# A change to a kernel

A Trainium2 kernel in raw Bass. Each change is traced through the code before it is run; then its result is given, and at the end why.

## The inputs

The reference program's inputs, by name, type and shape:

~~~text
x: float32 [1250, 512]
src: int32 [20000]
dst: int32 [20000]
L0_gnn_W1: float32 [512, 1024]
L0_gnn_b1: float32 [1024]
L0_gnn_W2: float32 [1024, 512]
L0_gnn_b2: float32 [512]
L0_mix_w_qkv: float32 [1536, 512]
L0_mix_w_out: float32 [512, 512]
L0_mix_b_out: float32 [512]
L0_ffn_w_gating: float32 [512, 6]
L0_ffn_gamma: float32 [512]
L0_ffn_w1: float32 [6, 512, 256]
L0_ffn_w2: float32 [6, 256, 512]
~~~

## The kernel

This version passes the check below. Parts that the changes do not touch are left out, as marked.

~~~python
import concourse.bass as bass
from concourse import mybir
from contextlib import ExitStack, contextmanager
class Steps:
    def __init__(self, eng, sem):
        self.eng, self.sem, self.n, self.i, self.per = eng, sem, 0, None, 0
    def mark(self, ins):
        ins.then_inc(self.sem, 1)
        self.n += 1
    def wait(self):
        self.eng.wait_ge(self.sem, self.n if self.i is None else self.i * self.per + self.n)
    def link(self, ins):
        self.mark(ins)
        self.wait()
    @contextmanager
    def loop(self, count, per):
        base = self.n
# ... lines 18 to 23 left out
def gps_layer_kernel(nc, x_d, src_d, dst_d, dstt_d, W1_d, b1_d, W2_d, b2_d, wqkv_d, wout_d, bout_d, wg_d, gamma_d,
                     w1_d, w2_d, out_d, slots_d, yslots_d):
    fp32, fp16, i32, i16 = mybir.dt.float32, mybir.dt.float16, mybir.dt.int32, mybir.dt.int16
    ALU, ACT, AX = mybir.AluOpType, mybir.ActivationFunctionType, mybir.AxisListType
    ds = bass.ds
    N, D = x_d.shape
    H = W1_d.shape[1]
    EX, HE = w1_d.shape[0], w1_d.shape[2]
    B = 125
# ... lines 33 to 38 stand in the diff
    WC = NB * W
    TT = 4
    R = 4
    CH = [(0, 417), (417, 417), (834, 416)]
    P2 = NB // 2
    S6 = 64.0
# ... lines 45 to 50 left out
    BIG = 12582912.0
    EXACT = 2048.0
# ... lines 53 to 55 left out
    base = 16512
    PP = base
    Q = PP + 50048
    RR = Q + 57344
    S = RR + 20480
    T = S + 20480
    WO = T + 20480
    X = WO + 8192
    MI = X + 20480
    at = [MI]
    def sb(name, shape, dt, off):
        return nc.alloc_sbuf_tensor_at(name, shape, dt, offset=off)
    def misc(name, shape, dt):
        n = mybir.dt.size(dt) if hasattr(mybir.dt, "size") else {fp32: 4, i32: 4, fp16: 2, i16: 2}[dt]
        for s in shape[1:]:
            n *= s
        off = at[0]
        at[0] += (n + 31) // 32 * 32
        assert at[0] <= 229368, name
        return sb(name, shape, dt, off)
    xnT = sb("xnT", [128, KC, 2, N], fp16, PP)
    wqkv = sb("wqkv", [128, KC, 2, 3 * D], fp16, PP + 20032)
    Chi = sb("Chi", [B, NB, N], fp16, PP)
    Clo = sb("Clo", [B, NB, N], fp16, PP + 25024)
    oneb = sb("oneb", [B, ET * B], fp16, Q)
# ... lines 81 to 84 left out
    sel = sb("sel", [2 * KC, KC, 128], fp32, Q + 42048)
    rc8 = sb("rc8", [2 * KC, N], fp32, T + 8192)
    W1s = sb("W1s", [128, KC, 2, H], fp16, Q)
# ... lines 88 to 94 stand in the diff
    hThi = sb("hThi", [128, HC, N], fp16, RR)
    xe = sb("xe", [B, NB, 2, D], fp16, RR)
    wqst = sb("wqst", [128, KC, 3 * D], fp32, S)
    kv = sb("kv", [B, 2, 2, 2, D], fp16, S + 24576)
    xnt = sb("xnt", [B, 2, D], fp32, S + 32768)
    xhl = sb("xhl", [B, 2, 2, D], fp16, S + 36864)
    wost = sb("wost", [128, KC, D], fp32, S)
# ... lines 102 to 110 stand in the diff
    ex = sb("ex", [128, 2, 512], fp32, WO)
    kf = sb("kf", [B, 2, D], fp32, WO + 4096)
# ... lines 113 to 115 left out
    xv = sb("xv", [B, NB, D], fp32, X)
    xg = sb("xg", [B, NB, 2, D], fp16, X)
# ... lines 118 to 125 left out
    colb = misc("colb", [B, B], i16)
    idh = misc("idh", [128, 128], fp16)
    idf = misc("idf", [128, 128], fp32)
    onf = misc("onf", [B, 128], fp32)
    onh = misc("onh", [B, 128], fp16)
    zeh = misc("zeh", [B, 128], fp16)
# ... lines 132 to 134 left out
    srb = misc("srb", [B, ET], fp32)
    b64 = misc("b64", [128, HC], fp32)
    bcur = misc("bcur", [128, 2], fp32)
    large = misc("large", [B, 1], fp16)
    dmax = misc("dmax", [B, 1], fp32)
    code = misc("code", [B, NB, EX], fp32)
    tnum = misc("tnum", [B, EX, NB], fp32)
    oh16 = misc("oh16", [B, NB * EX], fp16)
    bia = misc("bia", [B, D], fp32)
# ... lines 144 to 152 left out
    tab = misc("tab", [1, 128], i32)
    flg = misc("flg", [1, 4], i32)
    st = misc("st", [B, NB, 6], fp32)
# ... lines 156 to 161 stand in the diff
    sm = misc("sm", [B, 2, 24], fp32)
    lg = misc("lg", [B, NB, EX], fp32)
# ... lines 164 to 168 left out
    i_de = sb("i_de", [B, ET], i32, PP + 46720 + 1024)
# ... lines 170 to 177 left out
    f_e = sb("f_e", [NW, 8], fp32, E0 + 3200)
    f_tri = sb("f_tri", [NW, NW + 7], fp32, E0 + 3264)
    f_s = sb("f_s", [B, 3, ET], fp32, E0 + 3584)
    rt = sb("rt", [B, 16, NB, EX], fp32, WO)
    bank = [nc.alloc_psum_tensor(f"bank{b}", [128, 512], fp32) for b in range(8)]
# ... lines 183 to 186 left out
    def claim(stage, counts, signalled=True):
        for b, n in counts.items():
            first[stage, b], told[stage, b] = uses[b], signals[b]
            uses[b] += n
            signals[b] += n * signalled
# ... lines 192 to 208 stand in the diff
    claim("l2", {0: P2, 1: P2})
    claim("xmT", {2: P2, 3: P2})
# ... lines 211 to 216 left out
    with ctx:
        def sem(name):
            return ctx.enter_context(nc.semaphore(name))
        full = [sem(f"bank{b}_written") for b in range(8)]
        free = [sem(f"bank{b}_read") for b in range(8)]
        def can_write(pe, stage, b, k=0):
            pe.wait_ge(free[b], first[stage, b] + k)
        def is_full(eng, stage, b, k=0):
            eng.wait_ge(full[b], k + (told[stage, b] + 1))
        def was_read(eng, stage, b, k=0):
            eng.wait_ge(free[b], k + (first[stage, b] + 1))
        x_in = [sem("x_in0"), sem("x_in1")]
        dt_in, de_in, se_in = sem("dst_tiles_in"), sem("dst_in"), sem("src_in")
        wq_in = [sem(f"wqkv_in{c}") for c in range(KC)]
        small_in, wo_in, bia_in = sem("small_in"), sem("wout_in"), sem("bias_in")
# ... lines 232 to 237 stand in the diff
        xn_ready, xhi_ready, xlo_ready = ([sem(f"{n}{u}") for u in range(2)] for n in ("xn", "xn_hi", "xn_lo"))
        wqhi, wqlo = sem("wqkv_hi"), sem("wqkv_lo")
        dsteps, asteps, psteps = sem("vector_step"), sem("scalar_step"), sem("gpsimd_step")
        ranges, counts = sem("tile_ranges"), sem("window_counts")
        kf_ready, khi, klo, vhi = ([sem(f"{n}{u}") for u in range(2)] for n in ("kf", "k_hi", "k_lo", "v_hi"))
        ctx_used = [sem("kv_used0"), sem("kv_used1")]
        onehots = sem("source_onehots")
        eq_free = [sem("exp_q_used0"), sem("exp_q_used1")]
# ... lines 246 to 254 stand in the diff
        h2hi = [sem("h2_hi0"), sem("h2_hi1")]
        gms = sem("gamma_scaled")
# ... lines 257 to 267 left out
        hid_h, hid_l = ([sem(f"{n}{u}") for u in range(2)] for n in ("hid_hi", "hid_lo"))
        y_out = [sem("y_out0"), sem("y_out1")]
        fin, stored = sem("final"), sem("stored")
        block = ctx.enter_context(nc.Block())
# ... lines 272 to 283 stand in the diff
                sp.dma_start(wqst[:, c, :], wq[:, c, :]).then_inc(wq_in[c], 16)
            sp.dma_start(wgs[:, :, :], wg_d.rearrange("(c p) e -> p c e", p=128)).then_inc(small_in, 16)
            sp.dma_start(b1s[:, :], b1_d).then_inc(small_in, 16)
            sp.dma_start(gam[:, :], gamma_d).then_inc(small_in, 16)
            sp.wait_ge(zrow_r, 1)
# ... lines 289 to 324 left out
            for h in range(2):
                sp.wait_ge(fin, 5 * h + 5)
                for a, b in HALVES:
                    sp.dma_start(oh[a:b, 5 * h:5 * h + 5, :], acc[a:b, 5 * h:5 * h + 5, :]).then_inc(stored, 16)
            sp.wait_ge(stored, 64)
# ... lines 330 to 335 stand in the diff
            for t in (onf, onh, tri, mbd, sel):
                pool.memset(t[:, :, :] if t is sel else t[:, :], 1.0).then_inc(cst0, 1)
            pool.memset(f_tri[:, :], 1.0).then_inc(cst0, 1)
            pool.iota(colv[:, :, :], [[B, NB], [-1, W]], base=0, channel_multiplier=0).then_inc(consts, 1)
            pool.iota(posw[:, :], [[W, NW]], base=0, channel_multiplier=0,
                      allow_small_or_imprecise_dtypes=True).then_inc(consts, 1)
# ... lines 342 to 348 stand in the diff
                      allow_small_or_imprecise_dtypes=True).then_inc(consts, 1)
            pool.iota(tix[:, 0:2], [[80, 2]], base=1, channel_multiplier=1,
                      allow_small_or_imprecise_dtypes=True).then_inc(consts, 1)
            pool.iota(tix[:, 2:4], [[-80, 2]], base=256, channel_multiplier=-1,
                      allow_small_or_imprecise_dtypes=True).then_inc(consts, 1)
# ... lines 354 to 365 left out
            pool.affine_select(out=v, in_=v, compare_op=ALU.is_ge, fill=0.0, base=-DH,
                               pattern=[[0, DH]], channel_multiplier=1).then_inc(consts, 1)
            pool.affine_select(out=sel[:, :, :], in_=sel[:, :, :], compare_op=ALU.is_ge, fill=0.0, base=0,
                               pattern=[[128, KC], [1, 128]], channel_multiplier=-DH).then_inc(sel_half, 1)
            pool.wait_ge(sel_half, 1)
            pool.affine_select(out=sel[:, :, :], in_=sel[:, :, :], compare_op=ALU.is_ge, fill=0.0, base=DH - 1,
                               pattern=[[-128, KC], [-1, 128]], channel_multiplier=DH).then_inc(consts, 1)
            b2row = b2_d.rearrange("(a n) -> a n", a=1).to_broadcast([B, D])
# ... lines 374 to 391 stand in the diff
                    o = n * KC * 2 * HE
                    w = w1s[:, o:o + KC * 2 * HE].rearrange("p (c h n) -> p c h n", c=KC, h=2)
# ... lines 394 to 415 left out
        def _(pe):
            for b in range(8):
                pe.sem_inc(full[b], 1)
                pe.sem_inc(free[b], 1)
            for u in range(2):
                pe.sem_inc(ctx_used[u], 1)
            def split_mm(out, lhs, rhs, start, stop, **kw):
# ... lines 423 to 429 stand in the diff
                    pe.wait_ge(xlo_ready[u], k + 2)
                    can_write(pe, "xT", u, k)
# ... lines 432 to 435 left out
                    last.then_inc(full[u], 1)
# ... lines 437 to 450 left out
            def ctx_block(k, u):
# ... lines 452 to 455 left out
                for p in range(KC):
                    cols = slice(128 * p, 128 * p + 128)
                    split_mm(bank[4][:, cols], lambda h: kv[:, u, 1, h, cols], lambda h: kv[:, u, 0, h, cols],
                             False, False, skip_group_check=True)
                    for h in range(2):
# ... lines 461 to 467 stand in the diff
            pe.wait_ge(ranges, 1)
            for n in range(4):
                last = pe.transpose(bank[7][0:NW, 80 * n:80 * n + 80],
# ... lines 471 to 485 stand in the diff
                    can_write(pe, "q", b, k)
                    for c in range(KC):
                        last = split_mm(bank[b][:, 0:n], lambda p: wqkv[:, c, p, ds(k * 256 + u * 128, 128)],
# ... lines 489 to 494 stand in the diff
                          skip_group_check=True).then_inc(full[b], 1)
            q_rows(0, 1)
# ... lines 497 to 499 left out
            for m in range(2):
                pe.wait_ge(eq_free[m], 7)
            for b, (a, m) in enumerate(CH):
                can_write(pe, "heads", b)
                for p in range(KC):
# ... lines 505 to 510 stand in the diff
            pe.wait_ge(cxlo, 1)
            for p in range(KC):
                b = 4 + p % 2
# ... lines 514 to 519 stand in the diff
                        was_read(pe, "heads", n)
                    can_write(pe, "den", b, p // 2)
# ... lines 522 to 528 stand in the diff
                    s0 = pe.value_load(tab[0:1, ds(w, 1)], min_val=0, max_val=NW * ET)
                s1 = pe.value_load(tab[0:1, ds(w + 1, 1)], min_val=0, max_val=NW * ET)
# ... lines 531 to 536 left out
                with pe.Fori(s0, s1) as n:
                    t = ((n - s0) * TT + b0).with_bounds(min_val=0, max_val=ET - TT)
                    pe.wait_ge(keyed, n + 1)
                    ones, dests = oneb[:, ds(t * B, TT * B)], ring[:, ds((n % R) * (TT * WC), TT * WC)]
# ... lines 541 to 545 left out
                pe.matmul(bank[b][0:B, 0:1], zeh[0:B, 0:B], zeh[0:B, 0:1], start=False, stop=True,
                          skip_group_check=True).then_inc(full[b], 1)
                return s1
            def mix(a, k, u):
# ... lines 550 to 559 left out
            with pe.Fori(0, P2) as k:
                s = None
                for j in range(JW):
                    s = window(k, j, s)
                    if j in (1, 3):
# ... lines 565 to 596 stand in the diff
                        can_write(pe, "l1", b, k)
                        cols = ds(k * 256 + u * 128, 128)
                        for s in range(NB - 1):
# ... lines 600 to 605 stand in the diff
                                    pe.matmul(bank[b][:, 0:n], xg[:, s, h, cols], Clo[:, s, a:a + n],
                                              start=False, stop=False)
# ... lines 608 to 610 left out
                        last.then_inc(full[b], 1)
# ... lines 612 to 729 left out
        def _(act):
# ... lines 731 to 747 left out
            def k_block(k, u):
# ... lines 749 to 751 left out
                act.activation(kf[:, u, :], bank[2 * u][0:B, :], ACT.Relu, scale=UN).then_inc(free[2 * u], 1)
                is_full(act, "kv", 2 * u + 1, k)
                act.wait_ge(ctx_used[u], k + 1)
                act.activation(kv[:, u, 1, 0, :], bank[2 * u + 1][0:B, :], ACT.Copy, scale=1.0 / S6)\
                    .then_inc(vhi[u], 1)
                act.wait_ge(kf_ready[u], k + 1)
                act.activation(kv[:, u, 0, 0, :], kf[:, u, :], ACT.Copy, scale=S6).then_inc(khi[u], 1)
# ... lines 759 to 764 stand in the diff
                for m in range(6):
                    (a, n), b = CH[m % 3], SETS[m // 3][m % 3]
                    is_full(act, "q", b, k)
                    act.wait_ge(eq_free[m % 2], k * 3 + (m // 2 + 1))
                    act.activation(ex[:, m % 2, 0:n], bank[b][:, 0:n], ACT.Exp, scale=UN * QS)
                    act.activation(qf[:, ds(k * 2 + m // 3, 1), a:a + n],
                                   bank[b][:, 0:n].rearrange("p (a n) -> p a n", a=1), ACT.Relu, scale=UN * QS)\
                        .then_inc(free[b], 1)
            act.wait_ge(wo_in, 16)
            for u in range(2):
                act.wait_ge(eq_free[u], 7)
            act.activation(wom[:, :, 0, :], wost[:, :, :], ACT.Copy, scale=S6).then_inc(wohi, 1)
            was_read(act, "ctx", 4)
            act.activation(cxs[:, :, 0, :], cxt[:, :, :], ACT.Copy).then_inc(cxhi, 1)
# ... lines 779 to 784 stand in the diff
                    act.activation(qq[:, p, 0, a:a + m], qf[:, p, a:a + m], ACT.Copy).then_inc(qhi, 1)
            with act.Fori(0, P2) as k:
                for j, b in enumerate(WB):
# ... lines 788 to 804 stand in the diff
            with act.Fori(0, 2) as k:
# ... lines 806 to 907 left out
        @block.vector
# ... lines 909 to 917 stand in the diff
                V.mark(last)
# ... lines 919 to 923 left out
            dve.reciprocal(rc[:, :], rc[:, :]).then_inc(rc1, 1)
            dve.wait_ge(rs1, 1)
            V.link(dve.tensor_scalar(rs64[:, :], rs[:, :], S6, None, ALU.mult))
            with dve.Fori(0, P2) as k:
                for u in range(2):
                    i = k * 2 + u
                    dve.wait_ge(xlo_ready[u], k + 1)
                    dve.tensor_scalar(xnt[:, u, :], xv[:, ds(i, 1), :].rearrange("p a n -> p (a n)"),
                                      mv[:, ds(i, 1), 0], rs64[:, ds(i, 1)],
                                      ALU.subtract, ALU.mult).then_inc(xn_ready[u], 1)
                for u in range(2):
                    dve.wait_ge(xhi_ready[u], k + 1)
                    dve.wait_ge(full[u], k + told["xT", u])
                    dve.tensor_tensor(xhl[:, u, 1, :], xnt[:, u, :], xhl[:, u, 0, :], ALU.subtract)\
                        .then_inc(xlo_ready[u], 1)
            for c in range(KC):
# ... lines 940 to 952 stand in the diff
            V.link(dve.tensor_copy(f_dt[:, :, :], i_dt[:, :, :]))
            V.mark(dve.tensor_reduce(f_mm[:, 0, :], f_dt[:, :, :], AX.X, ALU.min))
# ... lines 955 to 957 left out
            for r in range(2):
                V.mark(dve.tensor_scalar(f_in[:, 2, r, :], iow[:, :], f_mm[:, 1, r:r + 1], None, ALU.is_le))
                for q in range(2):
                    V.mark(dve.tensor_scalar(f_in[:, q, r, :], iow[:, :], f_mm[:, 0, r:r + 1],
                                             tix[:, 2 * q + r:2 * q + r + 1], ALU.is_ge, ALU.mult))
# ... lines 963 to 972 stand in the diff
            V.link(dve.tensor_tensor(f_e[:, 3:4], f_e[:, 5:6], f_e[:, 6:7], ALU.min))
            V.link(dve.tensor_tensor(f_e[:, 4:5], f_e[:, 4:5], f_e[:, 3:4], ALU.subtract))
            V.link(dve.tensor_scalar(f_e[:, 4:5], f_e[:, 4:5], 1.0 / TT, 0.5 - 0.5 / TT, ALU.mult, ALU.add))
# ... lines 976 to 984 stand in the diff
                    .then_inc(kf_ready[u], 1)
                dve.wait_ge(vhi[u], k + 1)
                dve.scalar_tensor_tensor(kv[:, u, 1, 1, :], bank[2 * u + 1][0:B, :], 1.0 / S6, kv[:, u, 1, 0, :],
                                         ALU.mult, ALU.subtract).then_inc(free[2 * u + 1], 1)
                dve.wait_ge(khi[u], k + 1)
                dve.scalar_tensor_tensor(kv[:, u, 0, 1, :], kf[:, u, :], S6, kv[:, u, 0, 0, :],
                                         ALU.mult, ALU.subtract).then_inc(klo[u], 1)
# ... lines 992 to 1002 stand in the diff
                last = dve.scalar_tensor_tensor(cxt[:, p, :], bank[4][:, 128 * p:128 * p + 128], CXS, mbd[:, :],
                                                ALU.mult, ALU.mult)
            last.then_inc(free[4], 1)
            V.link(dve.memset(ksum[:, :, :], 0.0))
            for p in range(KC):
# ... lines 1008 to 1013 stand in the diff
                    was_read(dve, "q", b, k)
                    q = qf[:, ds(k * 2 + m // 3, 1), a:a + n].rearrange("p a n -> p (a n)")
                    dve.scalar_tensor_tensor(q, ex[:, m % 2, 0:n], 1.0, q, ALU.min, ALU.add)\
                        .then_inc(eq_free[m % 2], 1)
# ... lines 1018 to 1021 left out
            dve.tensor_tensor(cxs[:, :, 1, :], cxt[:, :, :], cxs[:, :, 0, :], ALU.subtract).then_inc(cxlo, 1)
            for b, (a, m) in enumerate(CH):
# ... lines 1024 to 1029 stand in the diff
                dve.scalar_tensor_tensor(wom[:, p, 1, :], bank[b][:, :], 1.0 / 16, wom[:, p, 0, :],
                                         ALU.mult, ALU.subtract).then_inc(free[b], 1)
            for p in range(KC):
                for n, ((a, m), b) in enumerate(zip(CH, SETS[p % 2])):
                    is_full(dve, "den", b, p // 2)
                    dve.tensor_tensor(qf[:, p, a:a + m], qf[:, p, a:a + m], bank[b][:, 0:m], ALU.mult)\
                        .then_inc(qn_ready, 1)
# ... lines 1037 to 1043 stand in the diff
                w = k * JW + j
                if j == 0:
# ... lines 1046 to 1048 left out
                dve.wait_ge(full[WB[j - 2]], k + (told["win", WB[j - 2]] + (j >= 2)))
# ... lines 1050 to 1052 left out
                with dve.Fori(s0, s1) as n:
                    t = ((n - s0) * TT + b0).with_bounds(min_val=0, max_val=ET - TT)
                    dve.wait_ge(slots_free, n + 1)
                    keys, dests = key[:, ds(t, TT)], ring[:, ds((n % R) * (TT * WC), TT * WC)]
                    for v in range(TT):
                        last = dve.tensor_scalar(dests[:, v * WC:v * WC + WC],
                                                 colw[:, :, :].rearrange("p a n -> p (a n)"),
                                                 keys[:, v:v + 1], negw[:, ds(w, 1)], ALU.subtract, ALU.is_equal)
                    last.then_inc(keyed, 1)
# ... lines 1062 to 1070 stand in the diff
                dve.scalar_tensor_tensor(acc[:, i, :], bank[4 + u][0:B, :].rearrange("p (a n) -> p a n", a=1),
                                         2.0 ** -20, xv[:, i, :], ALU.mult, ALU.add).then_inc(free[4 + u], 1)
            def windows(k, first):
                s = None
                for j in range(JW):
# ... lines 1076 to 1078 left out
                    elif not first:
                        counts_low(k - 1, JW + j - 2)
                    if j == 3:
# ... lines 1082 to 1123 stand in the diff
                is_full(dve, "l1", b, k)
                dve.wait_ge(y_l[m % 2], k * 3 + (m // 2 + 1))
                dve.tensor_tensor(ftmp[:, m % 2, 0:n], bank[b][:, 0:n], dbc[:, a:a + n], ALU.mult)\
                    .then_inc(free[b], 1)
# ... lines 1128 to 1294 left out
~~~

## The check

Each version is built for the chip and then run in the instruction-level simulator with its race detector on. The run must end, and the outputs must be finite and agree with the reference within bounds. A version can fail by a data race, a semaphore race, a deadlock, NaN or inf, wrong values, a read of memory that it has not written, or a refusal by the build. The simulator fills memory that was never written with NaN and refuses most reads of bytes that still belong to an earlier tile.

## Change 1, to the kernel above

~~~diff
--- before.py
+++ after.py
@@ -33,6 +33,7 @@
     NB = N // B
     KC, HC, EC = D // 128, H // 128, HE // 128
     ET = src_d.shape[1]
+    EB = ET // NB
     W = 50
     NW = N // W
     JW = 2 * B // W
@@ -88,7 +89,7 @@
     W2s = sb("W2s", [128, HC, 2, D], fp16, Q + 16384)
     gstage = sb("gstage", [128, 3, 1024], fp32, Q + 32768)
     hTlo = sb("hTlo", [128, HC, N], fp16, Q + 32768)
-    ftmp = sb("ftmp", [128, 2, 512], fp32, Q + 52800)
+    ftmp = sb("ftmp", [128, 2, 512], fp32, WO)
     w1s = sb("w1s", [128, EX * KC * 2 * HE], fp16, Q)
     w2s = sb("w2s", [128, EX * EC * 2 * D], fp16, Q + 24576)
     qf = sb("qf", [128, KC, N], fp32, RR)
@@ -102,9 +103,13 @@
     cxt = sb("cxt", [128, KC, 128], fp32, T)
     cxs = sb("cxs", [128, KC, 2, 128], fp16, T + 2048)
     qq = sb("qq", [128, KC, 2, N], fp16, S)
-    dbc = sb("dbc", [128, N], fp32, RR)
-    diag = sb("diag", [B, NB, B], fp32, S)
-    xgt = sb("xgt", [B, 2, D], fp32, S + 8192)
+    dbc = sb("dbc", [128, N], fp32, Q + 51456)
+    diag = sb("diag", [B, NB, B], fp32, T + 13312)
+    xgt = sb("xgt", [B, 2, D], fp32, Q + 46208)
+    doh = sb("doh", [B, 2, EB * B], fp16, RR)
+    boh = sb("boh", [B, ET, NB], fp16, Q + 46208)
+    drb = sb("drb", [B, ET], fp32, Q + 49408)
+    dbl = sb("dbl", [B, ET], fp32, Q + 50048)
     y1T = sb("y1T", [128, KC, 2, N], fp16, S)
     est = sb("est", [128, 5, 1024], fp32, S)
     acc = sb("acc", [B, NB, D], fp32, T)
@@ -156,6 +161,9 @@
     mv = misc("mv", [B, NB, 2], fp32)
     rs = misc("rs", [B, NB], fp32)
     rs64 = misc("rs64", [B, NB], fp32)
+    rsg = misc("rsg", [B, NB], fp32)
+    degc = misc("degc", [B, NB], fp32)
+    mark = misc("mark", [B, 1], fp32)
     dinv = misc("dinv", [B, NB], fp32)
     dv64 = misc("dv64", [B, NB], fp32)
     rc = misc("rc", [B, NB], fp32)
@@ -192,17 +200,18 @@
     WB = [0, 1, 2, 3, 6]
     SETS = [(0, 1, 2), (3, 6, 7)]
     claim("xT", {0: P2, 1: P2})
-    claim("rng", {7: 1, 6: 1})
+    claim("deg", {6: 1})
+    claim("rng", {7: 2})
     claim("kv", {0: P2, 1: P2, 2: P2, 3: P2})
     claim("ctx", {4: 1, 5: 1})
     claim("q", {b: 2 for s in SETS for b in s})
     claim("heads", {0: 1, 1: 1, 2: 1})
     claim("M", {4: 2, 5: 2})
+    claim("large", {6: 1})
+    claim("dbc", {3: 1, 7: 1, 6: 1})
     claim("den", {b: 2 for s in SETS for b in s})
     claim("win", {b: P2 for b in WB})
     claim("mix", {4: P2, 5: P2})
-    claim("deg", {7: 1, 5: 1})
-    claim("dbc", {0: 1, 1: 1, 2: 1})
     claim("l1", {b: 2 for s in SETS for b in s})
     claim("w1", {b: 4 for s in SETS for b in s})
     claim("w2", {4: P2, 5: P2})
@@ -232,6 +241,7 @@
         g_in = [sem(f"gcn_weight_in{b}") for b in range(3)]
         e_in = [sem(f"expert_in{b}") for b in range(5)]
         consts = sem("constants")
+        consts0 = sem("first_constants")
         cst0, sel_half = sem("constants_cleared"), sem("heads_one_sided")
         bias_added = sem("bias_added")
         rc1, rs1 = sem("var_reciprocal"), sem("rstd")
@@ -246,9 +256,11 @@
         wohi, wolo = sem("wout_hi"), sem("wout_lo")
         cxhi, cxlo = sem("context_hi"), sem("context_lo")
         mhi, qn_ready, qhi = sem("M_hi"), sem("q_scaled"), sem("q_hi")
+        rsg_r = sem("rstd_by_degree")
+        dst_keys = sem("dst_blocks_known")
         looped, keyed, slots_free, chi = sem("window_loops"), sem("tile_keyed"), sem("ring_slots"), sem("counts_hi")
         deg_rc, dinv_r, diag_r, ind_r = (sem(n) for n in ("deg_reciprocal", "dinv", "diag", "large"))
-        xg_t, xg_h, xg_l = ([sem(f"{n}{u}") for u in range(2)] for n in ("xg_t", "xg_hi", "xg_lo"))
+        xg_t, xg_h, xg_l = sem("xg_t"), sem("xg_hi"), sem("xg_lo")
         ghi, glo = sem("gcn_weight_hi"), sem("gcn_weight_lo")
         y_h, y_l = ([sem(f"{n}{u}") for u in range(2)] for n in ("y_hi", "y_lo"))
         h_h, h_l = ([sem(f"{n}{u}") for u in range(2)] for n in ("h_hi", "h_lo"))
@@ -272,12 +284,12 @@
         HALVES = ((0, 112), (112, B))
         @block.sync
         def _(sp):
+            sp.dma_start(i_de[:, :], dst_d).then_inc(de_in, 16)
             xh = x_d.rearrange("(t p) f -> p t f", p=B)
             for h in range(2):
                 for a, b in HALVES:
                     sp.dma_start(xv[a:b, 5 * h:5 * h + 5, :], xh[a:b, 5 * h:5 * h + 5, :]).then_inc(x_in[h], 16)
             sp.dma_start(i_dt[:, :, :], dstt_d.rearrange("(r p) e -> p r e", p=80)).then_inc(dt_in, 16)
-            sp.dma_start(i_de[:, :], dst_d).then_inc(de_in, 16)
             sp.dma_start(i_se[:, :], src_d).then_inc(se_in, 16)
             wq = wqkv_d.rearrange("(c p) n -> p c n", p=128)
             for c in range(KC):
@@ -330,6 +342,11 @@
         @block.gpsimd
         def _(pool):
             S_ = Steps(pool, psteps)
+            pool.iota(colb[:, :], [[1, B]], base=0, channel_multiplier=0).then_inc(consts0, 1)
+            pool.iota(code[:, :, :], [[0, NB], [-1, EX]], base=EX, channel_multiplier=0,
+                      allow_small_or_imprecise_dtypes=True)
+            pool.iota(tnum[:, :, :], [[0, EX], [1, NB]], base=0, channel_multiplier=0,
+                      allow_small_or_imprecise_dtypes=True).then_inc(consts0, 1)
             pool.memset(zrow[:, :], 0.0).then_inc(zrow_r, 1)
             for t in (idh, idf, zeh):
                 pool.memset(t[:, :], 0.0).then_inc(cst0, 1)
@@ -342,7 +359,6 @@
             pool.iota(negp[:, :], [[0, 1]], base=0, channel_multiplier=-1,
                       allow_small_or_imprecise_dtypes=True).then_inc(consts, 1)
             pool.iota(colw[:, :, :], [[N, NB], [1, W]], base=0, channel_multiplier=0).then_inc(consts, 1)
-            pool.iota(colb[:, :], [[1, B]], base=0, channel_multiplier=0).then_inc(consts, 1)
             pool.iota(negw[:, :], [[-W, NW]], base=0, channel_multiplier=0,
                       allow_small_or_imprecise_dtypes=True).then_inc(consts, 1)
             pool.iota(iow[:, :], [[1, NW]], base=0, channel_multiplier=0,
@@ -374,18 +390,23 @@
             borow = bout_d.rearrange("(a n) -> a n", a=1).to_broadcast([B, D])
             pool.dma_start(bia[:, :], b2row).then_inc(bia_in, 16)
             pool.dma_start(bst[:, :], borow).then_inc(bia_in, 16)
-            pool.iota(code[:, :, :], [[0, NB], [-1, EX]], base=EX, channel_multiplier=0,
-                      allow_small_or_imprecise_dtypes=True)
-            pool.iota(tnum[:, :, :], [[0, EX], [1, NB]], base=0, channel_multiplier=0,
-                      allow_small_or_imprecise_dtypes=True).then_inc(consts, 1)
             pool.wait_ge(bia_in, 32)
             S_.link(pool.tensor_tensor(out=bia[:, :], in0=bia[:, :], in1=bst[:, :], op=ALU.add))
-            with pool.Fori(0, P2) as i:
-                for u in range(2):
-                    was_read(pool, "mix", 4 + u, i)
-                    a = acc[:, ds(i * 2 + u, 1), :]
-                    pool.tensor_tensor(out=a, in0=a, in1=bia[:, :].rearrange("p (a n) -> p a n", a=1), op=ALU.add)\
-                        .then_inc(bias_added, 1)
+            pool.wait_ge(rsg_r, 1)
+            for i in range(NB):
+                u, k = i % 2, i // 2
+                was_read(pool, "mix", 4 + u, k)
+                if i > 1:
+                    pool.wait_ge(xg_l, i - 1)
+                pool.tensor_scalar(out=xgt[:, u, :], in0=xv[:, i, :], scalar1=mv[:, i, 0:1], scalar2=rsg[:, i:i + 1],
+                                   op0=ALU.subtract, op1=ALU.mult).then_inc(xg_t, 1)
+                pool.tensor_tensor(out=acc[:, i, :], in0=acc[:, i, :], in1=bia[:, :], op=ALU.add)\
+                    .then_inc(bias_added, 1)
+                pool.wait_ge(xg_t, i + 1)
+                pool.tensor_copy(out=xg[:, i, 0, :], in_=xgt[:, u, :]).then_inc(xg_h, 1)
+                pool.wait_ge(xg_h, i + 1)
+                pool.tensor_tensor(out=xg[:, i, 1, :], in0=xgt[:, u, :], in1=xg[:, i, 0, :], op=ALU.subtract)\
+                    .then_inc(xg_l, 1)
             for n in range(2 * EX):
                 pool.wait_ge(ehi, n + 1)
                 if n < EX:
@@ -423,7 +444,7 @@
                 for n, (a, b) in enumerate(((0, 0), (0, 1), (1, 0))):
                     last = pe.matmul(out, lhs(a), rhs(b), start=start and n == 0, stop=stop and n == 2, **kw)
                 return last
-            pe.wait_ge(consts, 10)
+            pe.wait_ge(consts, 9)
             with pe.Fori(0, P2) as k:
                 for u in range(2):
                     pe.wait_ge(xhi_ready[u], k + 1)
@@ -461,7 +482,17 @@
                         last = pe.matmul(bank[5][:, p:p + 1], kv[:, u, 0, h, cols], onh[:, 0:1],
                                          start=False, stop=False, skip_group_check=True)
                 last.then_inc(ctx_used[u], 1)
-            pe.wait_ge(consts, 16)
+            pe.wait_ge(consts, 15)
+            pe.wait_ge(dst_keys, 1)
+            def degrees(k, u):
+                pe.wait_ge(onehots, k * 2 + (u + 1))
+                for v in range(EB):
+                    pe.matmul(bank[6][0:B, 0:NB], doh[:, u, v * B:v * B + B],
+                              boh[:, ds(k * (2 * EB) + (u * EB + v), 1), :].rearrange("p a n -> p (a n)"),
+                              start=False, stop=False, skip_group_check=True)
+            can_write(pe, "deg", 6)
+            pe.matmul(bank[6][0:B, 0:NB], zeh[0:B, 0:B], zeh[0:B, 0:NB], start=True, stop=False,
+                      skip_group_check=True)
             for b in (4, 5):
                 pe.matmul(bank[b][:, 0:1], zeh[:, :], zeh[:, 0:1], start=True, stop=False, skip_group_check=True)
             kv_block(0, 0)
@@ -471,15 +502,19 @@
                                     f_g[:, n // 2, n % 2, :], idf[0:80, 0:80])
             last.then_inc(full[7], 1)
             pe.wait_ge(counts, 1)
-            pe.matmul(bank[6][0:1, 0:NW + 1], f_e[:, 2:3], f_tri[:, 0:NW + 1], start=True, stop=True)
-            pe.matmul(bank[6][0:1, 64:64 + NW], f_e[:, 3:4], idf[0:NW, 0:NW], start=True, stop=True)\
-                .then_inc(full[6], 1)
+            was_read(pe, "rng", 7, 0)
+            pe.matmul(bank[7][0:1, 0:NW + 1], f_e[:, 2:3], f_tri[:, 0:NW + 1], start=True, stop=True)
+            pe.matmul(bank[7][0:1, 64:64 + NW], f_e[:, 3:4], idf[0:NW, 0:NW], start=True, stop=True)\
+                .then_inc(full[7], 1)
             with pe.Fori(0, P2 - 1) as k:
                 kv_block(k, 1)
+                degrees(k, 0)
                 ctx_block(k, 0)
                 kv_block(k + 1, 0)
+                degrees(k, 1)
                 ctx_block(k, 1)
             kv_block(P2 - 1, 1)
+            degrees(P2 - 1, 0)
             ctx_block(P2 - 1, 0)
             def q_rows(k, u):
                 for (a, n), b in zip(CH, SETS[u]):
@@ -489,6 +524,9 @@
                                         lambda p: xnT[:, c, p, a:a + n], c == 0, c == KC - 1)
                     last.then_inc(full[b], 1)
             q_rows(0, 0)
+            degrees(P2 - 1, 1)
+            pe.matmul(bank[6][0:B, 0:NB], zeh[0:B, 0:B], zeh[0:B, 0:NB], start=False, stop=True,
+                      skip_group_check=True).then_inc(full[6], 1)
             ctx_block(P2 - 1, 1)
             for b in (4, 5):
                 pe.matmul(bank[b][:, 0:1], zeh[:, :], zeh[:, 0:1], start=False, stop=True,
@@ -505,6 +543,9 @@
                     last = pe.matmul(bank[b][0:2 * KC, 0:m], ksum[:, p, :], qf[:, p, a:a + m],
                                      start=(p == 0), stop=(p == KC - 1))
                 last.then_inc(full[b], 1)
+            can_write(pe, "large", 6)
+            pe.wait_ge(ind_r, 1)
+            pe.matmul(bank[6][0:1, 0:1], large[:, 0:1], onh[:, 0:1], start=True, stop=True).then_inc(full[6], 1)
             pe.wait_ge(wohi, 1)
             pe.wait_ge(wolo, 1)
             pe.wait_ge(cxhi, 1)
@@ -514,6 +555,14 @@
                 can_write(pe, "M", b, p // 2)
                 split_mm(bank[b][:, :], lambda h: cxs[:, p, h, :], lambda h: wom[:, p, h, :], True, True)\
                     .then_inc(full[b], 1)
+            pe.wait_ge(diag_r, 1)
+            for i in range(NB):
+                b, o = (3, 7, 6)[i // 4], B * (i % 4)
+                if i % 4 == 0:
+                    can_write(pe, "dbc", b)
+                last = pe.matmul(bank[b][:, o:o + B], onf[:, :], diag[:, i, :], start=True, stop=True)
+                if i % 4 == 3 or i == NB - 1:
+                    last.then_inc(full[b], 1)
             for p in range(KC):
                 for n, ((a, m), b) in enumerate(zip(CH, SETS[p % 2])):
                     if p == 0:
@@ -522,7 +571,7 @@
                     pe.matmul(bank[b][:, 0:m], sel[:, p, :], rc8[:, a:a + m], start=True, stop=True)\
                         .then_inc(full[b], 1)
             pe.wait_ge(onehots, NB)
-            was_read(pe, "rng", 6)
+            was_read(pe, "rng", 7, 1)
             def window(k, j, s0):
                 w, b = k * JW + j, WB[j]
                 if j == 0:
@@ -565,32 +614,9 @@
                         mix(k * 2 + j // 2, k, j // 2)
             for b in WB:
                 was_read(pe, "win", b, P2 - 1)
-            can_write(pe, "deg", 7)
-            def degree(i):
-                for a in range(NB):
-                    for h, C in enumerate((Chi, Clo)):
-                        last = pe.matmul(bank[7][0:B, ds(i, 1)], C[:, a, ds(i * B, B)], onh[:, 0:1],
-                                         start=(a == 0 and h == 0), stop=(a == NB - 1 and h == 1))
-                return last
-            with pe.Fori(0, NB - 1) as i:
-                degree(i)
-            degree(NB - 1).then_inc(full[7], 1)
-            can_write(pe, "deg", 5)
-            pe.wait_ge(ind_r, 1)
-            pe.matmul(bank[5][0:1, 0:1], large[:, 0:1], onh[:, 0:1], start=True, stop=True).then_inc(full[5], 1)
-            pe.wait_ge(diag_r, 1)
-            for i in range(NB):
-                b, o = i // 4, B * (i % 4)
-                if i % 4 == 0:
-                    can_write(pe, "dbc", b)
-                last = pe.matmul(bank[b][:, o:o + B], onf[:, :], diag[:, i, :], start=True, stop=True)
-                if i % 4 == 3 or i == NB - 1:
-                    last.then_inc(full[b], 1)
-            was_read(pe, "deg", 5)
+            was_read(pe, "large", 6)
             some_low = pe.value_load(flg[0:1, 0:1], min_val=0, max_val=1)
-            for u in range(2):
-                pe.wait_ge(xg_h[u], P2)
-                pe.wait_ge(xg_l[u], P2 + 1)
+            pe.wait_ge(xg_l, NB - 1)
             with pe.Fori(0, 2) as k:
                 for u in range(2):
                     for (a, n), b in zip(CH, SETS[u]):
@@ -600,6 +626,7 @@
                             for h in range(2):
                                 pe.matmul(bank[b][:, 0:n], xg[:, s, h, cols], Chi[:, s, a:a + n],
                                           start=(s == 0 and h == 0), stop=False)
+                        pe.wait_ge(xg_l, NB)
                         with pe.If(some_low > 0):
                             for s in range(NB):
                                 for h in range(2):
@@ -759,6 +786,8 @@
             with act.Fori(0, P2) as k:
                 k_block(k, 0)
                 k_block(k, 1)
+            act.wait_ge(deg_rc, 1)
+            act.activation(dinv[:, :], rc[:, :], ACT.Sqrt).then_inc(dinv_r, 1)
             for u in range(2):
                 act.wait_ge(klo[u], P2 + 1)
             with act.Fori(0, 2) as k:
@@ -779,6 +808,10 @@
             for p in range(KC):
                 is_full(act, "M", 4 + p % 2, p // 2)
                 act.activation(wom[:, p, 0, :], bank[4 + p % 2][:, :], ACT.Copy, scale=1.0 / 16).then_inc(mhi, 1)
+            for i, b in enumerate((3, 7, 6)):
+                is_full(act, "dbc", b)
+                m = min(4 * B, N - 4 * B * i)
+                act.activation(dbc[:, 4 * B * i:4 * B * i + m], bank[b][:, 0:m], ACT.Copy).then_inc(free[b], 1)
             for p in range(KC):
                 for n, (a, m) in enumerate(CH):
                     act.wait_ge(qn_ready, 3 * p + n + 1)
@@ -788,17 +821,6 @@
                     is_full(act, "win", b, k)
                     act.activation(Chi[:, :, ds(k * (2 * B) + j * W, W)],
                                    bank[b][0:B, 0:WC].rearrange("p (a n) -> p a n", n=W), ACT.Copy).then_inc(chi, 1)
-            act.wait_ge(deg_rc, 1)
-            act.activation(dinv[:, :], rc[:, :], ACT.Sqrt).then_inc(dinv_r, 1)
-            with act.Fori(0, P2) as k:
-                for u in range(2):
-                    act.wait_ge(xg_t[u], k + 1)
-                    act.activation(xg[:, ds(k * 2 + u, 1), 0, :],
-                                   xgt[:, u, :].rearrange("p (a n) -> p a n", a=1), ACT.Copy).then_inc(xg_h[u], 1)
-            for b in range(3):
-                is_full(act, "dbc", b)
-                m = min(4 * B, N - 4 * B * b)
-                act.activation(dbc[:, 4 * B * b:4 * B * b + m], bank[b][:, 0:m], ACT.Copy).then_inc(free[b], 1)
             for n in range(KC):
                 act.wait_ge(g_in[n % 3], 16 * (n // 3 + 1))
                 act.activation(W1s[:, n, 0, :], gstage[:, n % 3, :], ACT.Copy, scale=S6).then_inc(ghi, 1)
@@ -909,9 +931,18 @@
         def _(dve):
             V = Steps(dve, dsteps)
             dve.sem_inc(slots_free, R)
-            for s in (xlo_ready, klo, eq_free, xg_l, y_l, h_l, hid_l):
+            for s in (xlo_ready, klo, eq_free, y_l, h_l, hid_l):
                 for u in range(2):
                     dve.sem_inc(s[u], 1)
+            dve.wait_ge(consts0, 2)
+            dve.wait_ge(de_in, 16)
+            V.link(dve.tensor_copy(f_s[:, 2, :], i_de[:, :]))
+            V.link(dve.tensor_scalar(dbl[:, :], f_s[:, 2, :], 1.0 / B, -0.5 + 0.5 / B, ALU.mult, ALU.add))
+            V.link(dve.tensor_scalar(dbl[:, :], dbl[:, :], BIG, BIG, ALU.add, ALU.subtract))
+            V.mark(dve.scalar_tensor_tensor(drb[:, :], dbl[:, :], -float(B), f_s[:, 2, :], ALU.mult, ALU.add))
+            dve.tensor_tensor(boh[:, :, :], dbl[:, :].rearrange("p (t n) -> p t n", n=1).to_broadcast([B, ET, NB]),
+                              tnum[:, 0, :].rearrange("p (t n) -> p t n", t=1).to_broadcast([B, ET, NB]),
+                              ALU.is_equal).then_inc(dst_keys, 1)
             for i in range(NB):
                 dve.wait_ge(x_in[i // 5], 32)
                 last = dve.bn_stats(st[:, i, :], xv[:, i, :])
@@ -940,13 +971,11 @@
                 dve.wait_ge(wqhi, c + 1)
                 dve.scalar_tensor_tensor(wqkv[:, c, 1, :], wqst[:, c, :], S6, wqkv[:, c, 0, :],
                                          ALU.mult, ALU.subtract).then_inc(wqlo, 1)
-            dve.wait_ge(consts, 12)
+            dve.wait_ge(consts, 15)
             dve.wait_ge(se_in, 16)
-            dve.wait_ge(de_in, 16)
             V.link(dve.tensor_copy(f_s[:, 0, :], i_se[:, :]))
             V.link(dve.tensor_scalar(f_s[:, 1, :], f_s[:, 0, :], 1.0 / B, -0.5 + 0.5 / B, ALU.mult, ALU.add))
             V.link(dve.tensor_scalar(f_s[:, 1, :], f_s[:, 1, :], BIG, BIG, ALU.add, ALU.subtract))
-            V.link(dve.tensor_copy(f_s[:, 2, :], i_de[:, :]))
             V.mark(dve.scalar_tensor_tensor(srb[:, :], f_s[:, 1, :], -float(B), f_s[:, 0, :], ALU.mult, ALU.add))
             V.link(dve.scalar_tensor_tensor(key[:, :], f_s[:, 1, :], float(N), f_s[:, 2, :], ALU.mult, ALU.add))
             dve.wait_ge(dt_in, 16)
@@ -963,10 +992,10 @@
             V.wait()
             dve.tensor_tensor(f_g[:, 0, :, :], f_in[:, 0, :, :], f_in[:, 2, :, :], ALU.mult)
             dve.tensor_tensor(f_g[:, 1, :, :], f_in[:, 1, :, :], f_in[:, 2, :, :], ALU.mult).then_inc(ranges, 1)
-            is_full(dve, "rng", 7)
+            is_full(dve, "rng", 7, 0)
             dve.tensor_reduce(f_e[:, 0:2], bank[7][0:NW, 0:320].rearrange("p (q n) -> p q n", q=2), AX.X, ALU.max)\
                 .then_inc(free[7], 1)
-            was_read(dve, "rng", 7)
+            was_read(dve, "rng", 7, 0)
             V.mark(dve.tensor_scalar(f_e[:, 4:5], f_e[:, 0:1], 1.0, None, ALU.max))
             V.link(dve.tensor_scalar(f_e[:, 5:6], f_e[:, 1:2], -1.0, 256.0, ALU.mult, ALU.add))
             V.link(dve.tensor_scalar(f_e[:, 6:7], f_e[:, 4:5], 1.0, None, ALU.subtract))
@@ -976,9 +1005,9 @@
             V.link(dve.tensor_scalar(f_e[:, 2:3], f_e[:, 4:5], BIG, BIG, ALU.add, ALU.subtract))
             V.link(dve.tensor_scalar(f_e[:, 5:6], f_e[:, 2:3], -float(TT), float(ET), ALU.mult, ALU.add))
             dve.tensor_tensor(f_e[:, 3:4], f_e[:, 3:4], f_e[:, 5:6], ALU.min).then_inc(counts, 1)
-            is_full(dve, "rng", 6)
-            dve.tensor_copy(tab[0:1, 0:NW + 1], bank[6][0:1, 0:NW + 1])
-            dve.tensor_copy(tab[0:1, 64:64 + NW], bank[6][0:1, 64:64 + NW]).then_inc(free[6], 1)
+            is_full(dve, "rng", 7, 1)
+            dve.tensor_copy(tab[0:1, 0:NW + 1], bank[7][0:1, 0:NW + 1])
+            dve.tensor_copy(tab[0:1, 64:64 + NW], bank[7][0:1, 64:64 + NW]).then_inc(free[7], 1)
             def k_low(k, u):
                 was_read(dve, "kv", 2 * u, k)
                 dve.scalar_tensor_tensor(kf[:, u, :], ex[0:B, u, :], 1.0, kf[:, u, :], ALU.min, ALU.add)\
@@ -992,11 +1021,21 @@
             with dve.Fori(0, P2) as k:
                 for u in range(2):
                     k_low(k, u)
-                    for s in range(ET // NB):
-                        t = k * (2 * ET // NB) + (u * (ET // NB) + s)
-                        last = dve.tensor_scalar(oneb[:, ds(t * B, B)], colb[:, :], srb[:, ds(t, 1)], None,
+                    dve.wait_ge(ctx_used[u], k + 1)
+                    first_tile = k * (2 * EB) + u * EB
+                    ones = oneb[:, ds(first_tile * B, EB * B)]
+                    rows, dests = srb[:, ds(first_tile, EB)], drb[:, ds(first_tile, EB)]
+                    for v in range(EB):
+                        dve.tensor_scalar(ones[:, v * B:v * B + B], colb[:, :], rows[:, v:v + 1], None, ALU.is_equal)
+                        last = dve.tensor_scalar(doh[:, u, v * B:v * B + B], colb[:, :], dests[:, v:v + 1], None,
                                                  ALU.is_equal)
                     last.then_inc(onehots, 1)
+            is_full(dve, "deg", 6)
+            dve.tensor_scalar(degc[:, :], bank[6][0:B, 0:NB], 1.0, None, ALU.add).then_inc(free[6], 1)
+            was_read(dve, "deg", 6)
+            dve.reciprocal(rc[:, :], degc[:, :]).then_inc(deg_rc, 1)
+            V.link(dve.tensor_reduce(dmax[:, :], degc[:, :], AX.X, ALU.max))
+            dve.tensor_scalar(large[:, :], dmax[:, :], EXACT, None, ALU.is_gt).then_inc(ind_r, 1)
             is_full(dve, "ctx", 4)
             is_full(dve, "ctx", 5)
             for p in range(KC):
@@ -1008,6 +1047,12 @@
                 last = dve.tensor_scalar(ksum[:, p, 2 * p:2 * p + 2], mbd[:, 0:128:DH], bank[5][:, p:p + 1], BDS,
                                          ALU.mult, ALU.mult)
             last.then_inc(free[5], 1)
+            dve.wait_ge(dinv_r, 1)
+            for i in range(NB):
+                last = dve.tensor_scalar(diag[:, i, :], idf[0:B, 0:B], dinv[:, i:i + 1], None, ALU.mult)
+            last.then_inc(diag_r, 1)
+            V.mark(dve.tensor_scalar(dv64[:, :], dinv[:, :], 1.0 / S6, None, ALU.mult))
+            dve.tensor_tensor(rsg[:, :], rs64[:, :], dinv[:, :], ALU.mult).then_inc(rsg_r, 1)
             with dve.Fori(0, 2) as k:
                 for m in range(6):
                     (a, n), b = CH[m % 3], SETS[m // 3][m % 3]
@@ -1024,6 +1069,8 @@
                 is_full(dve, "heads", b)
                 V.link(dve.tensor_scalar(rc8[:, a:a + m], bank[b][0:2 * KC, 0:m], 1e-8 / (N * 1024.0), None, ALU.add))
                 dve.reciprocal(rc8[:, a:a + m], rc8[:, a:a + m]).then_inc(free[b], 1)
+            is_full(dve, "large", 6)
+            dve.tensor_scalar(flg[0:1, 0:1], bank[6][0:1, 0:1], 0.0, None, ALU.is_gt).then_inc(free[6], 1)
             for p in range(KC):
                 b = 4 + p % 2
                 dve.wait_ge(mhi, p + 1)
@@ -1037,7 +1084,7 @@
                     dve.wait_ge(qhi, 3 * p + n + 1)
                     dve.tensor_tensor(qq[:, p, 1, a:a + m], qf[:, p, a:a + m], qq[:, p, 0, a:a + m], ALU.subtract)\
                         .then_inc(free[b], 1)
-            was_read(dve, "rng", 6)
+            was_read(dve, "rng", 7, 1)
             dve.wait_ge(cleared, 16)
             was_read(dve, "den", 7, 1)
             def window(k, j, s0):
@@ -1062,9 +1109,12 @@
                 return s1
             def counts_low(k, j):
                 cols = ds(k * (2 * B) + j * W, W)
+                with dve.If(some_low > 0):
+                    dve.wait_ge(chi, k * JW + (j + 1))
+                    dve.tensor_tensor(Clo[:, :, cols], bank[WB[j]][0:B, 0:WC].rearrange("p (a n) -> p a n", n=W),
+                                      Chi[:, :, cols], ALU.subtract)
                 dve.wait_ge(chi, k * JW + (j + 1))
-                dve.tensor_tensor(Clo[:, :, cols], bank[WB[j]][0:B, 0:WC].rearrange("p (a n) -> p a n", n=W),
-                                  Chi[:, :, cols], ALU.subtract).then_inc(free[WB[j]], 1)
+                dve.tensor_copy(mark[:, :], bank[WB[j]][0:B, 0:1]).then_inc(free[WB[j]], 1)
             def mixed(k, u):
                 is_full(dve, "mix", 4 + u, k)
                 i = ds(k * 2 + u, 1)
@@ -1082,42 +1132,19 @@
                         mixed(k, 0)
                     if j == 0 and not first:
                         mixed(k - 1, 1)
+            was_read(dve, "large", 6)
+            some_low = dve.value_load(flg[0:1, 0:1], min_val=0, max_val=1)
             windows(0, True)
             with dve.Fori(0, P2 - 1) as k:
                 windows(k + 1, False)
             counts_low(P2 - 1, JW - 2)
             counts_low(P2 - 1, JW - 1)
             mixed(P2 - 1, 1)
-            is_full(dve, "deg", 7)
-            dve.reciprocal(rc[:, :], bank[7][0:B, 0:NB]).then_inc(deg_rc, 1)
-            dve.tensor_reduce(dmax[:, :], bank[7][0:B, 0:NB], AX.X, ALU.max).then_inc(free[7], 1)
-            was_read(dve, "deg", 7)
-            dve.tensor_scalar(large[:, :], dmax[:, :], EXACT, None, ALU.is_gt).then_inc(ind_r, 1)
-            dve.wait_ge(dinv_r, 1)
-            for i in range(NB):
-                last = dve.tensor_scalar(diag[:, i, :], idf[0:B, 0:B], dinv[:, i:i + 1], None, ALU.mult)
-            last.then_inc(diag_r, 1)
-            V.mark(dve.tensor_scalar(dv64[:, :], dinv[:, :], 1.0 / S6, None, ALU.mult))
-            V.link(dve.tensor_tensor(rs64[:, :], rs64[:, :], dinv[:, :], ALU.mult))
-            is_full(dve, "deg", 5)
-            dve.tensor_scalar(flg[0:1, 0:1], bank[5][0:1, 0:1], 0.0, None, ALU.is_gt).then_inc(free[5], 1)
-            with dve.Fori(0, P2) as k:
-                for u in range(2):
-                    i = k * 2 + u
-                    dve.wait_ge(xg_l[u], k + 1)
-                    dve.tensor_scalar(xgt[:, u, :], xv[:, ds(i, 1), :].rearrange("p a n -> p (a n)"),
-                                      mv[:, ds(i, 1), 0], rs64[:, ds(i, 1)],
-                                      ALU.subtract, ALU.mult).then_inc(xg_t[u], 1)
-                for u in range(2):
-                    dve.wait_ge(xg_h[u], k + 1)
-                    dve.tensor_tensor(xg[:, ds(k * 2 + u, 1), 1, :].rearrange("p a n -> p (a n)"), xgt[:, u, :],
-                                      xg[:, ds(k * 2 + u, 1), 0, :].rearrange("p a n -> p (a n)"), ALU.subtract)\
-                        .then_inc(xg_l[u], 1)
             for n in range(KC):
                 dve.wait_ge(ghi, n + 1)
                 dve.scalar_tensor_tensor(W1s[:, n, 1, :], gstage[:, n % 3, :], S6, W1s[:, n, 0, :],
                                          ALU.mult, ALU.subtract).then_inc(glo, 1)
-            for b in range(3):
+            for b in (3, 7, 6):
                 was_read(dve, "dbc", b)
             def y_full(k, m):
                 (a, n), b = CH[m % 3], SETS[m // 3][m % 3]
~~~

### Trace

1. The hunks, in order.
- `EB = ET // NB`.
- `ftmp` moves to WO.
- `dbc` to Q+51456, `diag` to T+13312, `xgt` to Q+46208; new `doh` (RR), `boh`, `drb`, `dbl`.
- New `rsg`, `degc`, `mark`.
- Claims: "deg" bank 6, "rng" twice on 7, "large" 6, "dbc" 3/7/6.
- Semaphores `consts0`, `rsg_r`, `dst_keys`; single `xg_t/h/l`.
- SP: `i_de` load first.
- Pool: `colb`, `code`, `tnum` iotas first; the xg split moves here.
- PE: `consts` 9, 15; `degrees` on bank 6; range matmuls on 7; "large", "dbc" earlier; waits `xg_l` 9, 10.
- ACT: Sqrt and `dbc` copies earlier; xg copy removed.
- DVE: destination keys, `doh`, `degc`, `diag`, `rsg`, `flg` earlier; `counts_low` gains an `If` and a copy into `mark`.

2. Sizes. `CH` ends at 1250, so NB=10, P2=5, JW=5. X holds 20480 bytes, so D=512, KC=4. `drb` to `dbl` is 640 bytes, so ET=160, EB=16. In Q: `oneb` 0..40000, `sel` 42048..44096, `gstage` up to 45056, `boh` 46208..49408, `drb` ..50048, `dbl` ..50688, `dbc` 51456..56456, under 57344. Lines 81 to 84, with further buffers, are left out. `misc` grows by 64+64+32 bytes; its total cannot be formed.

3. Constants. `colb` and `tnum` leave `consts`. `colb` came before the tenth increment, so 10→9 and 16→15 name the same producers, provided `tnum` was number 17; lines 354 to 365 are left out. DVE reads `tnum` and `colb` after `dve.wait_ge(consts0, 2)`, and `i_de` after `de_in` 16. `dbl` is linked before `drb` and `boh` read it; `drb` is marked and later `V.link` waits cover it.

4. Does `doh` get overwritten while PE reads it? Trip k=0: `ctx_used[u] >= 1` is met by PE's initial increment. Trip k=2: value 3 needs `ctx_block(1, u)`, issued after `degrees(1, u)`. The Trainium skill, "TensorE: Matmul & The Clock Gate", states that matmuls start and finish in program order, so those reads are complete. Trip k=4, u=1: value 5 comes from `ctx_block(3, 1)`. In the other direction `degrees(k, u)` waits `onehots >= 2k+u+1`, which needs `k_low(k, u)` and so `kv_block(k, u)`, always issued earlier on PE. No cycle forms. `boh` index peaks at 4·32+16+15=159.

5. `doh[:, 1]` is RR+4000..8000; `qf[:, 0, 834:1250]` is RR+3336..5000, and `q_rows(0, 0)` is issued before `degrees(P2 - 1, 1)`. Can ACT write `qf` early? `act.wait_ge(deg_rc, 1)` precedes the q loop; `deg_rc` follows `is_full(dve, "deg", 6)`, raised by the closing matmul after the last `degrees`. That wait shuts the overlap.

6. Bank 6 in PE order: deg, q twice, large, dbc, den twice, win, matching the claims. The zero matmul with `start=True` opens columns 0..9 and nothing else writes the bank until DVE's `degc` frees it. `was_read(dve, "deg", 6)` orders `degc` before the reciprocal and the reduce; `dmax` is linked. "large" is freed by the `flg` write, which DVE reaches after the heads loop and before the M step; PE issues "large" before M. Bank 7: `was_read(pe, "rng", 7, 0)` separates the reduce from the new matmuls, and two frees match the claim of 2. ACT copies `dbc` before waiting on `qn_ready`, so den on 3/6/7 can proceed.

7. Moved buffers. `diag` (T+13312..18312) sits above `rc8` (ends T+13192) and over `xnt`/`xhl` (T+12288..20480), whose readers precede the deg matmuls that DVE has waited for; `acc` overwrites it only after `is_full(dve, "mix", …)`. `ftmp` covers `ex`, and is written after `is_full(dve, "l1", b, k)`. `xgt` (..50304) covers `boh`, `drb`, `dbl`; Pool writes it after `rsg_r`, downstream of the deg read. With H=1024, `hTlo` ends at Q+52768 and overlaps `dbc` from 51456; its writers are left out.

8. Pool loop. All operands are SBUF. i=0: `was_read` mix bank 4 covers DVE's read of `xv[0]` and write of `acc[0]`; `xg_t >= 1` precedes overwriting those bytes as `xg[0]`; `xg_h >= 1` precedes the low part. i=2: `xg_l >= 1` frees slot 0. i=9: `xg_l >= 8`, final value 10. PE reads s=0..8 after `xg_l >= 9`, and s=9 after 10. Every pair here carries a wait.

9. Removed blocks. ACT now goes from the `chi` loop to `W1s` writes over `oneb`; its last `is_full(act, "win", b, k)` follows PE's last window matmul. DVE's `value_load(flg…)` follows `was_read(dve, "large", 6)`. `Clo` is now written only under `some_low > 0`; the printed PE read stands under the same test, other reads are left out.

10. The new `dve.tensor_copy(mark[:, :], bank[WB[j]][0:B, 0:1]).then_inc(free[WB[j]], 1)`. The bank read is safe against ACT through `dve.wait_ge(chi, k * JW + (j + 1))`. The write goes to the same 4 bytes per partition on all 25 calls. Is write w ordered before write w+1? Write 0 raises `free[0]`; its waiter is PE's window 5, on bank 0. Write 1 waits only `chi >= 2`, which ACT raises from window 1 without any dependence on `free[0]`. The printed waits between them, `full[WB[j - 2]]` and `slots_free`, belong to windows below 5. At the end `counts_low(4, 3)` and `counts_low(4, 4)` stand back to back with only `chi >= 25` between, and ACT can have raised that long before. DVE never waits on its own `free` increment there. Before the change each call wrote a disjoint slice of `Clo`.

11. Does queue order cover it? The Trainium skill, "VectorE: DVE Perf Modes", warns that the flush between consecutive DVE instructions is no visibility fence and measures stale reads without a semaphore; on two writes to the same bytes the Trainium skill does not say. The kernel itself guards that case with a semaphore: `V.link(dve.memset(ksum[:, :, :], 0.0))` precedes DVE's own writes into `ksum`. The `mark` writes have no such link, on any schedule.

12. Weighing. Steps 4 to 9 close on printed waits, apart from what stands in lines left out. The one unordered pair in the printed lines is write after write on `mark`, met first at the second `counts_low` and plainly at the last two. It changes no output value, so a pass remains possible if the detector accepts same-engine order for two writes. The forecast is a data race on `mark`.

Verdict before the run: it fails with a data race (chance of passing: 36 in 100).

### Result

The version failed with a data race.

~~~text
RaceCondition: Single-core race (core 0)
WRITE(mark_138) without proper synchronization with prior op WRITE(mark_138) which is DVE instruction #574, but this WRITE is only synchronized with DVE instructions through #569.
Prior Instruction I-6135 : DVE TensorCopy wait:S[counts_hi]>=1 out=[dt.float32@mark_138_set:[[1, 125], [1, 1]]] in=[dt.float32@bank0_set:[[512, 125], [1, 1]]]  update:S[bank0_read]++1
Current Instruction I-6231 : DVE TensorCopy wait:S[counts_hi]>=2 out=[dt.float32@mark_138_set:[[1, 125], [1, 1]]] in=[dt.float32@bank1_set:[[512, 125], [1, 1]]]  update:S[bank1_read]++1
~~~

## Why change 1 failed

Another version passed the same check. Against the failing version:

~~~diff
--- before.py
+++ after.py
@@ -163,7 +163,7 @@
     rs64 = misc("rs64", [B, NB], fp32)
     rsg = misc("rsg", [B, NB], fp32)
     degc = misc("degc", [B, NB], fp32)
-    mark = misc("mark", [B, 1], fp32)
+    mark = misc("mark", [B, NW], fp32)
     dinv = misc("dinv", [B, NB], fp32)
     dv64 = misc("dv64", [B, NB], fp32)
     rc = misc("rc", [B, NB], fp32)
@@ -1114,7 +1114,7 @@
                     dve.tensor_tensor(Clo[:, :, cols], bank[WB[j]][0:B, 0:WC].rearrange("p (a n) -> p a n", n=W),
                                       Chi[:, :, cols], ALU.subtract)
                 dve.wait_ge(chi, k * JW + (j + 1))
-                dve.tensor_copy(mark[:, :], bank[WB[j]][0:B, 0:1]).then_inc(free[WB[j]], 1)
+                dve.tensor_copy(mark[:, ds(k * JW + j, 1)], bank[WB[j]][0:B, 0:1]).then_inc(free[WB[j]], 1)
             def mixed(k, u):
                 is_full(dve, "mix", 4 + u, k)
                 i = ds(k * 2 + u, 1)
~~~

`misc("mark", [B, 1], fp32)` gives one fp32 word per partition, and all NW = 1250/50 = 25 calls of `counts_low` write it with `dve.tensor_copy(mark[:, :], bank[WB[j]][0:B, 0:1])`. The message names the first two: I-6135 (window 0, `counts_hi>=1`, bank0) and I-6231 (window 1, `counts_hi>=2`, bank1). The first raises `free[0]`, which PE awaits for window 5. The second waits on `chi >= 2`, which ACT raises after window 1 without depending on `free[0]`. So I-6231 is synchronized only through DVE #569, short of #574. The deciding rule comes from the message: two DVE writes to the same bytes need a wait that covers the first, or an explicit drain, between them, and queue order does not count. The kernel before the change has no `mark`; there `free` rode on the `Clo[:, :, cols]` write, with disjoint columns per window.

The repair widens `mark` to `[B, NW]` and writes `mark[:, ds(k * JW + j, 1)]`, columns 0 to 24, each once. No two writes share bytes, so the conflict is removed, not hidden; no ordering is added or needed.

No printed line reads `mark`, which only carries the increment, so the code indicates that only the checker objects; a chip was not run.

The trace in hindsight. Step 10 decided it, naming the write on `mark` by window 0 against window 1 with `chi >= 2`, the pair in the message. Step 11 inferred the rule from `V.link(dve.memset(ksum…))`; the message settles step 12's doubt: queue order is not accepted. Steps 3 and 9 rested on left-out lines, step 2 left the `misc` total open, and step 7 left the `hTlo`/`dbc` overlap open. The passing version keeps all those lines, so the simulator accepts them; on a chip, not run. The trace named no second fault.

To carry over. When a change adds a dummy write only to carry a semaphore increment inside a repeated block, check whether successive trips write the same bytes and whether any wait links one trip's write to the next. Without such a link or an explicit drain, the race detector reports it even on DVE's own queue.
